# A change to a kernel

A Trainium2 kernel in raw Bass. Each change is traced through the code before it is run; then its result is given, and at the end why.

## The inputs

From the reference program:

~~~python
kernel_name = 'mk_macaron_d1_jaxref_r4_01ad4f'
~~~

The reference program's inputs, by name, type and shape:

~~~text
L0_attn_hidden_states: float32 [2, 2048, 256]
L0_attn_Wq: float32 [512, 256]
L0_attn_bq: float32 [512]
L0_attn_Wk: float32 [512, 256]
L0_attn_bk: float32 [512]
L0_attn_Wv: float32 [512, 256]
L0_attn_bv: float32 [512]
L0_attn_Wo: float32 [256, 512]
L0_attn_bo: float32 [256]
L0_ffn_w_gate: float32 [704, 256]
L0_ffn_w_up: float32 [704, 256]
L0_ffn_w_down: float32 [256, 704]
~~~

## The kernel

This version passes the check below. Parts that the changes do not touch are left out, as marked.

~~~python
from contextlib import ExitStack
import numpy as np
import concourse.bass as bass
from concourse import mybir
F32 = mybir.dt.float32
F32R = mybir.dt.float32r
ALU = mybir.AluOpType
ACT = mybir.ActivationFunctionType
AX_X = mybir.AxisListType.X
P = 128
BLOCK = 16
SIX = 6.0
# ... lines 13 to 18 left out
def macaron_kernel(nc, x_in, wq, bq, wk, bk, wv, bv, wo, bo, w_gate, w_up, w_down, out):
    T, D = x_in.shape
    I = w_gate.shape[0]
    E = wq.shape[0]
    B = 2
    S = T // B
    NT = T // P
    NS = S // P
    KD = D // P
    KE = E // P
    G = 2 * I
# ... lines 30 to 33 left out
    HK = I // P
    HR = I - HK * P
    NG = S // 512
    QT = 4
    NQ = NT // QT
    HQ = NQ // B
    CH = NS
# ... lines 41 to 43 left out
    NL = D + 2
    ROOT = float(np.sqrt(D))
    SCALE = 1.0 / float(np.sqrt(D))
    LEAD = 4
# ... lines 48 to 51 left out
    with ctx:
        def sb(name, shape, dt=F32, at=ctx):
            return at.enter_context(nc.sbuf_tensor(name, shape, dt))
# ... lines 55 to 66 left out
        nv = sb("nv", [P, KD, NL + D], F32R)
# ... lines 68 to 72 left out
        nmean = sb("nmean", [P, NT])
# ... lines 74 to 120 left out
        k_hi = sb("k_hi", [P, KD, S], F32R, at=att)
        k_lo = sb("k_lo", [P, KD, S], F32R, at=att)
        q_hi = sb("q_hi", [P, KD, QT * P], F32R, at=att)
        q_lo = sb("q_lo", [P, KD, QT * P], F32R, at=att)
        top = sb("top", [P, QT * P], at=att)
        plain = ExitStack()
        s_ring = sb("s_ring", [P, RING, QT * P], at=plain)
        plain.close()
        sb("slots_ahead_of_xk", [P, RING - 4, QT * P], at=plain)
        xk = sb("xk", [P, NS, D], at=plain)
        plain.close()
        sb("slots_ahead_of_xn", [P, RING - 2, QT * P], at=plain)
# ... lines 133 to 139 stand in the diff
        xv = sb("xv", [P, NS, 2 * D], F32R, at=att)
        m2 = sb("m2", [P, QT], at=att)
        mr = sb("mr", [P, QT], at=att)
# ... lines 143 to 147 left out
        bank_b = ps("bank_b", [P, 512])
# ... lines 149 to 154 left out
        dn = bank_b[:, 0:D]
# ... lines 156 to 158 left out
        woT_bank = (bank_b[:], bank2[:, 0, :])
        nv_bank = bank_b[:]
# ... lines 161 to 170 left out
        wc = {k: sem("w_" + k) for k in ("amax", "up", "neg", "inv", "y", "y_pool", "abs", "rnd", "grid", "q", "T", "hi",
                                         "sub", "lo")}
        aw = {k: sem("aw_" + k) for k in ("bcast", "bk", "row", "row_s", "woT", "woT_s", "m", "m_hi", "m_sub", "m_lo", "nv", "nv_hi",
# ... lines 174 to 185 left out
        T_done, hi_done, sub_done, lo_done = sem("T_done"), sem("hi_done"), sem("sub_done"), sem("lo_done")
        vector_lo, late_hi, late_lo = sem("vector_lo"), sem("late_hi"), sem("late_lo")
        dn_done, down_done, x_new, x_last = sem("dn_done"), sem("down_done"), sem("x_new"), sem("x_last")
# ... lines 189 to 192 left out
        xt_done, xvhi_done, xvlo_done, ones_set = sem("xt_done"), sem("xvhi_done"), sem("xvlo_done"), sem("ones_set")
        last_set, half_done, ahi_done, alo_done = sem("last_set"), sem("half_done"), sem("ahi_done"), sem("alo_done")
        asub_done, proj_done = sem("asub_done"), sem("proj_done")
        q_done, qhi_done, qlo_done, xb_done = sem("q_done"), sem("qhi_done"), sem("qlo_done"), sem("xb_done")
        s_done, evac_done, top_done, topT_done, m_done = (sem("s_done"), sem("evac_done"), sem("top_done"),
# ... lines 198 to 201 left out
        phi_done, plo_done, pv_done, ri_done, x_att = (sem("phi_done"), sem("plo_done"), sem("pv_done"),
                                                       sem("ri_done"), sem("x_att"))
# ... lines 204 to 223 left out
        def product_lowers(f, k):
            whole = sum(by_product(0, j) for j in range(-LEAD, NT)) if f else 0
            return whole + sum(by_product(f, j) for j in range(-LEAD, k + 1))
        def whole(f, k):
# ... lines 228 to 238 left out
        def negatives(f, k):
            before = sum(whole(0, j) for j in range(NT)) if f else 0
            return before + sum(whole(f, j) for j in range(k + 1))
# ... lines 242 to 247 left out
        def vector_lowers(f, k):
            whole = sum(by_vector(0, j) for j in range(NT)) if f else 0
            return whole + sum(by_vector(f, j) for j in range(k + 1))
# ... lines 251 to 254 left out
        def yabs_of(f, k, lo, hi):
            return yabs_sb[:, lo:hi] if early(k) or f and (at(k, 0) or at(k, 1)) else yabs[:, lo:hi]
# ... lines 257 to 259 left out
            return (bank5[:, 3:5, :], bank2[:], bank5[:, 2:4, :], bank2[:])[g]
        def query_bank(n, e):
            if e == 0:
# ... lines 263 to 268 stand in the diff
        def sums_slot(m):
            if m == HQ - 1:
                return (CH * HQ + 12) % RING
            return (CH * NQ if m >= NQ - 2 else CH * (m + 2) + 2) % RING
        def sums_hi(m, kd):
            return p_lo[:, sums_slot(m) + kd, :]
        def sums_lo(m, kd):
            return p_lo[:, sums_slot(m) + KD + kd, :]
        def out_bank(m, a):
            if m == NQ - 1:
                return (bank_b[:], bank5[:, 3, :], bank5[:, 4, :], bank5[:, 3, :])[a]
            return (bank2[:, 0, :], bank_b[:])[a % 2]
        def score_buf(n, c):
            return s_ring[:, (CH * n + c) % RING, :]
        def lower_buf(n, c):
            return p_lo[:, (CH * n + c) % RING, :]
        def upper_buf(n, c):
# ... lines 286 to 291 stand in the diff
            return isinstance(c, int) and c == value
        def part(c):
            return 0 if hidden(c) else I, Z if ahead(c) else I
        def weight_groups():
            for j in range(0, GT, 4):
                tiles = range(j, min(j + 4, GT))
                cols = slice(j * P, (tiles[-1] + 1) * P)
# ... lines 299 to 309 left out
        def group_bank(n, hi_dst):
            if n < G1:
                return (bank4[:, 0, :], bank4[:, 1, :], bank_b[:])[n % 3][:, 0:hi_dst.shape[1]]
# ... lines 313 to 353 left out
        def _(pool):
# ... lines 355 to 426 left out
            def value_weights_less_last():
                pool.wait_ge(wv_in, 16)
                nc.gpsimd.tensor_tensor(out=wv_d[:], in0=wv_s[:], in1=wv_s[:, :, D - 1:D].to_broadcast([P, KE, D]),
                                        op=ALU.subtract).then_inc(aw["wv_d"], 1)
# ... lines 431 to 434 left out
            def ffn_step(f):
                def residual(t, par):
                    pool.wait_ge(down_done, (NT - 1) * f + t + 1)
# ... lines 438 to 444 left out
                def scaled_by_pool(k):
                    lo = 0 if whole(f, k) else I
# ... lines 447 to 509 left out
            def p_lower(n, c):
                pool.wait_ge(phi_done, CH * n + c + 1)
                nc.gpsimd.tensor_tensor(out=lower_buf(n, c), in0=score_buf(n, c), in1=upper_buf(n, c).bitcast(F32),
                                        op=ALU.subtract).then_inc(plo_done, 1)
            def add_bias(t):
# ... lines 515 to 520 left out
                nc.gpsimd.tensor_tensor(out=x[:, t, :], in0=x[:, t, :], in1=bias_row[:],
                                        op=ALU.add).then_inc(xb_done, 1)
            def keys_normalised(g):
                pool.wait_ge(o_nmr, NG + g + 1)
                if g:
                    pool.wait_ge(kT_done, NG + g)
                else:
                    pool.wait_ge(pv_done, CH * (HQ - 2) + 12)
                for a in range(4):
                    t = NS + 4 * g + a
# ... lines 531 to 553 stand in the diff
                    if n != HQ and c in (5, 7, 9, 11):
                        add_bias(QT * (n - 1) + (c - 5) // 2)
                    if n == HQ - 1 and c == 14:
                        keys_normalised(0)
                    if n == NQ - 1 and c == 3:
                        inverse_std(n - 3)
                if n == HQ:
                    for a in range(QT):
                        add_bias(QT * (n - 1) + a)
                    for g in range(NG):
                        sum_inputs_normalised(g)
                if n == 1:
                    output_std(NG * B - 1)
                if n == HQ - 1:
                    keys_normalised(1)
                if 3 <= n < NQ - 1:
                    inverse_std(n - 3)
            p_lower(NQ - 1, 0)
            second_ffn(-5, 1)
            for c in range(1, 4):
                p_lower(NQ - 1, c)
# ... lines 575 to 600 left out
        def _(dve):
# ... lines 602 to 638 left out
            def weight_grid(i):
# ... lines 640 to 650 left out
                nc.vector.scalar_tensor_tensor(out=wgrid[:, i % 2, :], in0=wabs_i, scalar=ROUND, in1=wrnd[:],
                                               op0=ALU.max, op1=ALU.subtract).then_inc(wc["grid"], 1)
# ... lines 653 to 666 left out
            def ffn_step(f):
# ... lines 668 to 674 left out
                def scales(k, par):
                    lo, hi = part(k)
# ... lines 677 to 697 left out
                def to_grid(k):
                    lo, hi = part(k)
# ... lines 700 to 709 left out
                    nc.vector.scalar_tensor_tensor(out=grid[:, lo:hi], in0=abs_k, scalar=ROUND,
                                                   in1=rounded[:, lo:hi], op0=ALU.max,
                                                   op1=ALU.subtract).then_inc(grid_done, 1)
                def scaled(k):
                    lo, hi = part(k)
# ... lines 715 to 753 left out
                def lower(k, par):
# ... lines 755 to 759 left out
                    nc.vector.tensor_tensor(out=T_hi[HR:P, par, HK + KD, :], in0=bank[HR:P, HK + KD, :],
                                            in1=T_hi[HR:P, par, HK + KD, :].bitcast(F32),
                                            op=ALU.subtract).then_inc(vector_lo, 1)
                def lower_late(k, par):
                    bank = T_bank(k).rearrange("p a (n t) -> p (a n) t", t=P)
                    dve.wait_ge(late_hi, 2 * f + k - NT + 3)
                    nc.vector.tensor_tensor(out=T_lo[:, par, 0:4, :], in0=bank[:, 0:4, :],
                                            in1=T_hi[:, par, 0:4, :].bitcast(F32),
                                            op=ALU.subtract).then_inc(late_lo, 1)
# ... lines 769 to 771 left out
                    nc.vector.tensor_tensor(out=T_hi[HR:P, par, HK + KD, :], in0=bank[HR:P, HK + KD, :],
                                            in1=T_hi[HR:P, par, HK + KD, :].bitcast(F32),
                                            op=ALU.subtract).then_inc(late_lo, 1)
# ... lines 775 to 824 left out
            def keys_lower(b, g):
                dve.wait_ge(khi_done, b * NG + (g + 1))
                cols = slice(g * 512, (g + 1) * 512)
                nc.vector.tensor_tensor(out=k_lo[:, :, cols], in0=keys_bank(b, g), in1=k_hi[:, :, cols].bitcast(F32),
                                        op=ALU.subtract).then_inc(klo_done, 1)
            def queries_lower(n, e):
                dve.wait_ge(qhi_done, KD * n + e + 1)
# ... lines 832 to 842 stand in the diff
                if kd == 0:
                    dve.wait_ge(pv_done, CH * m + 15)
                nc.vector.tensor_tensor(out=sums_lo(m, kd), in0=sum_bank[:, kd, :],
                                        in1=sums_hi(m, kd).bitcast(F32), op=ALU.subtract).then_inc(alo_done, 1)
# ... lines 847 to 853 stand in the diff
                    other = score_buf(n, 0)
# ... lines 855 to 862 stand in the diff
            def shift_of(n):
                r = r_all[:, QT * n:QT * (n + 1)]
# ... lines 865 to 870 left out
                nc.vector.tensor_tensor(out=shift[:], in0=mr[:], in1=r, op=ALU.subtract).then_inc(sh_done, 1)
            def shifted(n, c):
                dve.wait_ge(spread_done, n + 1)
                dve.wait_ge(evac_done, CH * n + c + 1)
                p = score_buf(n, c)
                nc.vector.tensor_tensor(out=p, in0=p, in1=shift_bank, op=ALU.subtract).then_inc(diff_done, 1)
            def inverse_sum(n, a):
                dve.wait_ge(proj_done, QT * n + a + 1)
                nc.vector.reciprocal(rinv[:, a:a + 1], out_bank(n, a)[:, D + 1:D + 2]).then_inc(ri_done, 1)
            def new_x(n, a):
                t = QT * n + a
                dve.wait_ge(ri_done, t + 1)
                nc.vector.scalar_tensor_tensor(out=x[:, t, :], in0=out_bank(n, a)[:, 0:D], scalar=rinv[:, a:a + 1],
                                               in1=x[:, t, :], op0=ALU.mult, op1=ALU.add).then_inc(x_att, 1)
            def finish(n, *which):
                if which[0] == 0:
                    if n:
                        dve.wait_ge(x_att, QT * n)
                    dve.wait_ge(xb_done, QT * (n + 1))
                inverse_sum(n, which[0])
                for a in which[1:]:
# ... lines 892 to 897 stand in the diff
                for a in range(2 if g == NG - 1 else 4):
                    t = NS + 4 * g + a
                    nc.vector.tensor_scalar(out=xn[:, a, :], in0=x[:, t, :], scalar1=nmean[:, t:t + 1],
# ... lines 901 to 909 left out
            dve.wait_ge(x_new, NT - 1)
            dve.wait_ge(aw["rows_s"], 2)
# ... lines 912 to 920 stand in the diff
                    maximum(n - 1)
                    shift_of(n - 1)
# ... lines 923 to 931 left out
                    finish(n - 2, 0, 1)
# ... lines 933 to 936 left out
                    finish(n - 2, 2, 3)
# ... lines 938 to 946 left out
                    for c in range(8):
                        running_top(n, c)
                        if c + 12 < CH:
                            shifted(n - 1, c + 12)
                    sums_lower(n - 1, 0)
# ... lines 952 to 965 stand in the diff
                queries_lower(n, 0)
                maximum(n - 1)
                shift_of(n - 1)
# ... lines 969 to 976 stand in the diff
                    sums_lower(n - 2, 0)
                    sums_lower(n - 2, 1)
                    running_top(n, 0)
                    running_top(n, 1)
                    shifted(n - 1, 3)
                    finish(n - 2, 0, 1)
                    shifted(n - 1, 4)
                    finish(n - 2, 2, 3)
                    ahead_by, done = 3, 2
                for c in range(done, CH):
                    running_top(n, c)
# ... lines 988 to 994 left out
            n = NQ - 1
# ... lines 996 to 1011 left out
            finish(n - 1, 2, 3)
# ... lines 1013 to 1029 left out
            to_grid(0)
            scaled(1)
            second_product(2)
# ... lines 1033 to 1040 stand in the diff
        def _(act):
            act.wait_ge(half_set, 1)
            nc.scalar.activation(warm[:], mhalf[:, 0:1], ACT.Silu)
            act.wait_ge(ident_done, 1)
            nc.scalar.activation(neg_ident[:], ident[:], ACT.Copy, scale=-1.0).then_inc(neg_set, 1)
            nc.scalar.activation(nv[:, KD - 1, D:NL], ident[:, P - 2:P], ACT.Copy).then_inc(last_set, 1)
            def upper_group(n):
                _, hi_dst, lo_dst, _ = groups[n]
                act.wait_ge(wc["T"], n + 1)
                nc.scalar.activation(hi_dst, group_bank(n, hi_dst), ACT.Copy).then_inc(wc["hi"], 1)
            def lower_group(n):
                _, hi_dst, lo_dst, _ = groups[n]
                act.wait_ge(wc["sub"], n + 1)
                nc.scalar.activation(lo_dst, group_bank(n, hi_dst), ACT.Copy).then_inc(wc["lo"], 1)
# ... lines 1055 to 1097 left out
            def nv_upper():
                act.wait_ge(aw["nv"], KD)
# ... lines 1100 to 1143 left out
            def keys_upper(b, g):
                act.wait_ge(kT_done, b * NG + (g + 1))
                if b:
                    act.wait_ge(s_done, CH * HQ)
# ... lines 1148 to 1153 left out
            def keys_normalised_rest():
                act.wait_ge(o_nmr, 2 * NG)
                act.wait_ge(kT_done, 2 * NG - 1)
# ... lines 1157 to 1160 left out
            def sums_upper(m, kd):
                if kd == 0:
                    act.wait_ge(half_done, m + 1)
                    act.wait_ge(pv_done, CH * m + 14)
                else:
                    act.wait_ge(pv_done, CH * (m + 1))
                if m == NQ - 1:
                    act.wait_ge(proj_done, QT * m)
                nc.scalar.activation(sums_hi(m, kd), sum_bank[:, kd, :], ACT.Copy).then_inc(ahi_done, 1)
            def sums_rest(m, kd):
                act.wait_ge(asub_done, kd + 1)
                nc.scalar.activation(sums_lo(m, kd), sum_bank[:, kd, :], ACT.Copy).then_inc(alo_done, 1)
            def new_statistics(t):
                act.wait_ge(x_att, t + 1 if t < NT - QT else NT)
                statistics(t, NT + t)
            def ffn_step(f):
                def absolute(k):
                    lo, hi = part(k)
                    if last(k):
                        act.wait_ge(y_done, scaled_apart(f, k))
                        nc.scalar.activation(silu[:], z[:, lo:hi], ACT.Abs, scale=ROUND).then_inc(abs_done, 1)
# ... lines 1182 to 1185 left out
                    if f and at(k, 2):
                        act.wait_ge(x_att, NT)
                    if f == 0 and at(k, 0):
                        act.wait_ge(aw["row_s"], 1)
                    nc.scalar.activation(yabs_of(f, k, lo, hi), y[:, lo:hi], ACT.Abs, scale=ROUND).then_inc(abs_done, 1)
                def down_out(t, par):
# ... lines 1192 to 1194 left out
                    nc.scalar.activation(down[:, par, :], dn, ACT.Copy, scale=0.5).then_inc(down_done, 1)
# ... lines 1196 to 1347 left out
            def queries_upper(n):
                if n:
                    act.wait_ge(s_done, CH * n)
                for e in range(KD):
                    act.wait_ge(q_done, KD * n + e + 1)
                    nc.scalar.activation(q_hi[:, e, :], query_bank(n, e), ACT.Identity, bias=bqk[:, e:e + 1],
                                         scale=1.0).then_inc(qhi_done, 1)
            def sum_inputs_upper(b, g):
# ... lines 1356 to 1362 stand in the diff
                nc.scalar.activation(xv[:, 4 * g:4 * g + 4, 0:D - 1], of[:, :, 0:D - 1], ACT.Copy).then_inc(xvhi_done, 1)
            def evacuate(n, c):
                g = CH * n + c
                act.wait_ge(s_done, g + 1)
                if g >= RING:
                    act.wait_ge(pv_done, g - RING + 1)
                if n == HQ and c < 2:
                    act.wait_ge(kT_done, B * NG)
                if n % HQ != 1 and n >= 2 and c == 2:
                    act.wait_ge(proj_done, QT * (n - 1))
                if n == HQ and c == 12:
# ... lines 1374 to 1379 stand in the diff
                p = score_buf(n, c)
                nc.scalar.activation(p, p, ACT.Exp, scale=SCALE).then_inc(exp_done, 1)
            def p_upper(n, c):
                g = CH * n + c
                act.wait_ge(exp_done, g + 1)
                if g >= PR:
                    act.wait_ge(pv_done, g - PR + 1)
                else:
                    act.wait_ge(kT_done, NG)
                    act.wait_ge(xvlo_done, NG)
                nc.scalar.activation(upper_buf(n, c), score_buf(n, c), ACT.Copy).then_inc(phi_done, 1)
# ... lines 1391 to 1393 left out
            for edge, value in ((D, 1.0), (2 * D, 0.0)):
                nc.scalar.activation(xv[:, :, edge - 1:edge], mhalf[:, 0:NS].unsqueeze(2), ACT.Copy,
                                     scale=-2.0 * value).then_inc(ones_set, 1)
            bias_rows()
            sum_inputs_upper(0, 0)
# ... lines 1399 to 1411 left out
            for n in range(1, NQ):
                if n == HQ:
# ... lines 1414 to 1427 left out
                    exponential(n - 1, 6)
                    keys_upper(1, 2)
                    p_upper(n - 1, 6)
                    keys_normalised_rest()
                    exponential(n - 1, 7)
                    p_upper(n - 1, 7)
                    keys_upper(1, 3)
                    for c in range(8, 10):
                        exponential(n - 1, c)
                        p_upper(n - 1, c)
                    for c in range(8):
                        if c + 10 < CH:
                            exponential(n - 1, c + 10)
                            p_upper(n - 1, c + 10)
                        evacuate(n, c)
                        if c in (3, 6):
                            new_statistics(QT * (n - 2) + c // 3 - 1)
                    sums_upper(n - 1, 0)
                    sums_upper(n - 1, 1)
                    evacuate(n, 8)
                    sum_inputs_upper(1, 0)
# ... lines 1449 to 1466 stand in the diff
                    exponential(n - 1, 1)
                    evacuate(n, 0)
                    sums_upper(n - 2, 0)
                    sums_upper(n - 2, 1)
                    p_upper(n - 1, 1)
                    evacuate(n, 1)
                for c in range(0 if n % HQ == 1 else 2, CH):
                    if n == NQ - 1 and c >= 9:
                        evacuate(n, c)
# ... lines 1476 to 1488 stand in the diff
            normalise(0)
            p_upper(n - 1, CH - 1)
            exponential(n, 0)
            absolute(-4)
            p_upper(n, 0)
            normalise(1)
            sums_upper(n - 1, 0)
            exponential(n, 1)
            sums_upper(n - 1, 1)
            p_upper(n, 1)
            for c in range(2, 4):
                exponential(n, c)
                p_upper(n, c)
# ... lines 1502 to 1505 left out
            for c in range(4, 9):
                exponential(n, c)
                p_upper(n, c)
# ... lines 1509 to 1538 left out
        def _(pe):
            def transpose(dst, src):
                return nc.tensor.transpose(dst, src, ident[:])
            def transpose_to(dst, src, first):
                return nc.tensor.matmul(dst, lhsT=src, rhs=ident[:], is_transpose=True, start=first, stop=True,
                                        skip_group_check=True)
# ... lines 1545 to 1558 left out
            def key_query_lower():
                pe.wait_ge(aw["m_hi"], 1)
                nc.tensor.matmul(m_bank, lhsT=neg_ident[:], rhs=m_hi[:].rearrange("p a d -> p (a d)"), start=False,
                                 stop=True, skip_group_check=True).then_inc(aw["m_sub"], 1)
# ... lines 1563 to 1569 left out
            def query_bias():
# ... lines 1571 to 1573 left out
                for n, col in enumerate(cols):
                    last = nc.tensor.matmul(bq_sum[:, n:n + 1], lhsT=col, rhs=one, start=n == 0, stop=True,
                                            skip_group_check=True)
# ... lines 1577 to 1584 left out
            def value_output_product(dt):
# ... lines 1586 to 1588 left out
                product(nv_bank[:, dt * D:(dt + 1) * D], wv_d[:, :, dt * P:(dt + 1) * P], woT,
                        dt == 0).then_inc(aw["nv"], 1)
            def value_output_lower():
                pe.wait_ge(aw["nv_hi"], 1)
                nc.tensor.matmul(nv_bank.rearrange("p (a d) -> p a d", d=D), lhsT=neg_ident[:], rhs=nv[:, :, 0:D],
                                 start=False, stop=True, skip_group_check=True).then_inc(aw["nv_sub"], 1)
# ... lines 1595 to 1599 left out
            def weight_lower(n):
                _, hi_dst, _, _ = groups[n]
                pe.wait_ge(wc["hi"], n + 1)
                nc.tensor.matmul(group_bank(n, hi_dst), lhsT=neg_ident[:], rhs=hi_dst, start=False, stop=True,
                                 skip_group_check=True).then_inc(wc["sub"], 1)
# ... lines 1605 to 1607 left out
            def transpose_group(n):
                srcs, hi_dst, _, pieces = groups[n]
                pe.wait_ge(wc["q"], pieces)
                if n < G1:
                    if n >= 3:
                        pe.wait_ge(wc["lo"], n - 2)
# ... lines 1614 to 1617 left out
                elif n == G1 + 2:
                    pe.wait_ge(wc["lo"], n - 1)
# ... lines 1620 to 1626 left out
            def gate_up(par, part):
                lo, hi = ((0, 512), (512, 1024), (1024, G))[part]
                terms = [(T, kd, w) for kd in range(KD)
# ... lines 1630 to 1637 left out
            def project_down_first(par, dn):
                terms = [(k, half) for k in range(HK) for half in (0, D)]
# ... lines 1640 to 1642 left out
            def project_down_rest(par, dn):
                terms = [(T_hi, HK + KD, HK, half) for half in (0, D)] + [(T_lo, k, k, 0) for k in range(HK)]
# ... lines 1645 to 1648 left out
            def transpose_chain(f, c):
# ... lines 1650 to 1654 left out
                for m, (n, col) in enumerate(cols):
# ... lines 1656 to 1658 left out
            def chain_lower(f, c, par):
                pe.wait_ge(hi_done, number(f, c))
                if hidden(c):
                    for bank in range(2):
                        last = nc.tensor.matmul(bank2[:, bank, :], lhsT=neg_ident[:],
                                                rhs=T_hi[:, par, 4 * bank:4 * bank + 4, :],
                                                start=False, stop=True, skip_group_check=True)
                else:
                    last = nc.tensor.matmul(bank2[:, 1, P:3 * P], lhsT=neg_ident[:],
                                            rhs=T_hi[:, par, HK:HK + KD, :],
                                            start=False, stop=True, skip_group_check=True)
                last.then_inc(sub_done, 1)
            def sums_subtracted(m, kd):
                pe.wait_ge(ahi_done, KD * m + kd + 1)
# ... lines 1673 to 1696 stand in the diff
                else:
                    pe.wait_ge(lo_done, product_lowers(f, k))
            def ffn_step(f):
                def step(c, par):
# ... lines 1701 to 1713 left out
                    if extra and c == 0:
                        transpose_group(G1 + 2)
                        pe.wait_ge(wc["lo"], G1 + 2)
                    if f and c == 0:
                        for kd in range(KD):
                            sums_subtracted(NQ - 1, kd)
                        pe.wait_ge(x_att, NT - QT)
# ... lines 1721 to 1732 left out
                    if f and c == 0:
                        project(NQ - 1, 0, 1, 2)
# ... lines 1735 to 1742 left out
                        weight_lower(G1 + 1)
                    if gated and c >= 0:
                        gate_up(1 - par, 2)
# ... lines 1746 to 1751 stand in the diff
                            pe.wait_ge(wc["lo"], len(groups))
                        pe.wait_ge(hi_done, number(f, c))
                        project_down_first(par, dn)
# ... lines 1755 to 1766 left out
                def down_late(par, dn):
                    pe.wait_ge(late_hi, 2 * f + par + 1)
                    if par == 0:
                        pe.wait_ge(down_done, (NT - 1) * f + NT - 2)
# ... lines 1771 to 1776 left out
                def down_late_rest(par, dn):
                    terms = [(T_lo, k, k, 0) for k in range(HK)] + [(T_hi, HK + KD, HK, half) for half in (0, D)]
# ... lines 1779 to 1824 left out
            pe.wait_ge(wc["lo"], G1)
# ... lines 1826 to 1835 left out
            rounds(0, -2)
            def queries(n, *halves):
                b, g = n // HQ, n % HQ
# ... lines 1839 to 1846 stand in the diff
                terms = [(m, kk, kd) for kd in range(KD)
                         for m, kk in ((m_hi, k_hi), (m_hi, k_lo), (m_lo, k_hi))]
                for e in halves or range(KD):
                    if n == 0 and e == 1:
                        pe.wait_ge(x_last, 1)
                    for i, (m, kk, kd) in enumerate(terms):
# ... lines 1853 to 1877 stand in the diff
                last.then_inc(topT_done, 1)
            def spread_shift(n):
                pe.wait_ge(sh_done, n + 1)
                if n:
                    pe.wait_ge(diff_done, CH * n)
                else:
                    pe.wait_ge(klo_done, NG)
                for a in range(QT):
                    last = transpose_to(shift_bank[:, a * P:(a + 1) * P],
                                        shift[:, a:a + 1].to_broadcast([P, P]), a == 0)
                last.then_inc(spread_done, 1)
            def weighted_half(n, c, kd, *parts):
                cols = slice(kd * P, (kd + 1) * P)
                for first in parts:
                    of, p = ((cols, upper_buf(n, c)), (slice(D + kd * P, D + (kd + 1) * P), upper_buf(n, c)),
                             (cols, lower_buf(n, c)))[first]
                    last = nc.tensor.matmul(sum_bank[:, kd, :], lhsT=xv[:, c, of], rhs=p,
                                            start=c == 0 and first == 0, stop=c == CH - 1 and first == 2,
                                            skip_group_check=True)
                if 2 in parts:
                    if kd:
                        last.then_inc(pv_done, 1)
                    elif c == CH - 1:
                        last.then_inc(half_done, 1)
            def wait_weighted(n, c):
                pe.wait_ge(phi_done, CH * n + c + 1)
                if n == 0 and c == 0:
                    pe.wait_ge(xvlo_done, NG)
                    pe.wait_ge(ones_set, 2)
                if n == HQ and c % 4 == 0:
                    pe.wait_ge(xvlo_done, NG + c // 4 + 1)
            def weighted_sum(n, c):
                wait_weighted(n, c)
                for kd in range(KD):
                    if c == 0 and n:
                        pe.wait_ge(alo_done, KD * (n - 1) + kd + 1)
# ... lines 1914 to 1932 left out
            scores(0, 0)
            pe.wait_ge(aw["rows_s"], 2)
            transpose_keys(0, 2)
            scores(0, 1)
            pe.wait_ge(klo_done, 2)
            transpose_keys(0, 3)
            for c in range(2, CH):
                scores(0, c)
# ... lines 1941 to 1953 stand in the diff
                            if c == 0:
                                project(n - 2, 2, 3)
                    for c in range(7):
                        scores(n, c)
                        weighted_sum(n - 1, c + 8)
                    scores(n, 7)
                    weighted_last(n - 1)
                    scores(n, 8)
                    project(n - 1, 0, 1)
                    scores(n, 9)
                    project(n - 1, 2, 3)
                    for c in range(10, CH):
                        scores(n, c)
# ... lines 1967 to 1978 stand in the diff
                            summed += 1
                    elif c == 0:
                        weighted_last(n - 2)
                    elif c == 1:
# ... lines 1983 to 1986 left out
                    elif 3 <= c < CH - 1 and c not in alone:
                        weighted_sum(n - 1, summed)
                        summed += 1
# ... lines 1990 to 1995 stand in the diff
                    weighted_pair(n - 1)
                    queries(n + 1)
                elif n + 1 < NQ:
# ... lines 1999 to 2001 left out
                    spread_shift(n)
                    weighted_sum(n - 1, CH - 2)
            n = NQ - 1
# ... lines 2005 to 2008 left out
            spread_shift(n)
# ... lines 2010 to 2015 left out
            chain_lower(1, -4, 0)
            weighted_sum(n, 2)
# ... lines 2018 to 2023 stand in the diff
            weighted_sum(n, 5)
            transpose_chain(1, -3)
# ... lines 2026 to 2028 left out
            pe.wait_ge(diff_done, CH * NQ)
# ... lines 2030 to 2067 left out
~~~

## The check

Each version is built for the chip and then run in the instruction-level simulator with its race detector on. The run must end, and the outputs must be finite and agree with the reference within bounds. A version can fail by a data race, a semaphore race, a deadlock, NaN or inf, wrong values, a read of memory that it has not written, or a refusal by the build. The simulator fills memory that was never written with NaN and refuses most reads of bytes that still belong to an earlier tile.

## Change 1, to the kernel above

~~~diff
--- before.py
+++ after.py
@@ -133,7 +133,7 @@
         xn = sb("xn", [P, 4, D], at=plain)
         plain.close()
         sb("slots_ahead_of_xt", [P, 14, QT * P], at=plain)
-        xt = sb("xt", [P, 8, D], at=plain)
+        xt = sb("xt", [P, 12, D], at=plain)
         plain.close()
         p_lo = sb("p_lo", [P, RING, QT * P], F32R, at=att)
         p_hi = sb("p_hi", [P, PR, QT * P], F32R, at=att)
@@ -263,6 +263,8 @@
                 return bank5[:, 0, :]
             return bank2[:, 1, :] if n else bank5[:, 1, :]
         def top_bank(n):
+            if n in (0, HQ, NQ - 1):
+                return bank_b[:]
             return bank2[:, 1, :] if n == HQ - 1 else bank5[:, 1, :]
         def keys_input(b, g, a):
             return xn[:, a, :] if b else xk[:, 4 * g + a, :]
@@ -286,6 +288,12 @@
             return p_hi[:, (CH * n + c) % PR, :]
         def score_bank(c):
             return bank5[:, c % 2, :]
+        def xt_group(g):
+            return xt[:, 4 * (g % 3):4 * (g % 3) + 4, :]
+        def from_ring(n, c):
+            return n == 0 and c < CH - 1 or n == HQ and 8 <= c < CH - 1
+        def from_bank_first(n, c):
+            return c == CH - 1 and n in (0, HQ - 1, HQ, NQ - 1)
         def tops(n, c):
             return (CH - 1) * n + c
         def at(c, value):
@@ -531,23 +539,18 @@
                     nc.gpsimd.tensor_scalar(out=xn[:, a, :], in0=x[:, t, :], scalar1=nmean[:, t:t + 1],
                                             scalar2=rstd[:, t:t + 1], op0=ALU.add,
                                             op1=ALU.mult).then_inc(xk2_done, 1)
-            def sum_inputs_lower(g):
-                pool.wait_ge(xvhi_done, g + 1)
-                t = slice(4 * g, 4 * g + 4)
-                nc.gpsimd.tensor_tensor(out=xv[:, t, D:2 * D - 1], in0=xk[:, t, 0:D - 1],
-                                        in1=xv[:, t, 0:D - 1].bitcast(F32), op=ALU.subtract).then_inc(xvlo_done, 1)
             def sum_inputs_normalised(g):
                 if g < 2:
                     pool.wait_ge(pv_done, CH * (HQ - 1) + 14)
+                elif g == 2:
+                    pool.wait_ge(pv_done, CH * HQ)
                 else:
-                    pool.wait_ge(xvlo_done, NG + g - 1)
+                    pool.wait_ge(xvlo_done, NG + 1)
                 for a in range(4):
                     t = NS + 4 * g + a
-                    nc.gpsimd.tensor_scalar(out=xt[:, 4 * (g % 2) + a, :], in0=x[:, t, :], scalar1=nmean[:, t:t + 1],
+                    nc.gpsimd.tensor_scalar(out=xt_group(g)[:, a, :], in0=x[:, t, :], scalar1=nmean[:, t:t + 1],
                                             scalar2=rstd[:, t:t + 1], op0=ALU.add,
                                             op1=ALU.mult).then_inc(xt_done, 1)
-            for g in range(NG):
-                sum_inputs_lower(g)
             for n in range(1, NQ):
                 for c in range(CH):
                     p_lower(n - 1, c)
@@ -832,11 +835,11 @@
                 nc.vector.scalar_tensor_tensor(out=q_lo[:, e, :], in0=query_bank(n, e), scalar=bqk[:, e:e + 1],
                                                in1=q_hi[:, e, :].bitcast(F32), op0=ALU.add,
                                                op1=ALU.subtract).then_inc(qlo_done, 1)
-            def sum_inputs_lower(g):
-                dve.wait_ge(xvhi_done, NG + g + 1)
+            def sum_inputs_lower(b, g):
+                dve.wait_ge(xvhi_done, NG * b + g + 1)
                 t = slice(4 * g, 4 * g + 4)
-                of = slice(4 * (g % 2), 4 * (g % 2) + 4)
-                nc.vector.tensor_tensor(out=xv[:, t, D:2 * D - 1], in0=xt[:, of, 0:D - 1],
+                of = xt_group(g) if b else xk[:, t, :]
+                nc.vector.tensor_tensor(out=xv[:, t, D:2 * D - 1], in0=of[:, :, 0:D - 1],
                                         in1=xv[:, t, 0:D - 1].bitcast(F32), op=ALU.subtract).then_inc(xvlo_done, 1)
             def sums_lower(m, kd):
                 dve.wait_ge(ahi_done, KD * m + kd + 1)
@@ -847,7 +850,10 @@
             def running_top(n, c):
                 if c == 0:
                     return
-                dve.wait_ge(evac_done, CH * n + c + 1)
+                if from_bank_first(n, c):
+                    dve.wait_ge(s_done, CH * n + c + 1)
+                else:
+                    dve.wait_ge(evac_done, CH * n + c + 1)
                 if c == 1:
                     if n:
                         dve.wait_ge(topT_done, n)
@@ -855,8 +861,8 @@
                 else:
                     dve.wait_ge(top_done, tops(n, c) - 1)
                     other = top[:]
-                nc.vector.tensor_tensor(out=top[:], in0=score_bank(c) if n else score_buf(n, c), in1=other,
-                                        op=ALU.max).then_inc(top_done, 1)
+                nc.vector.tensor_tensor(out=top[:], in0=score_buf(n, c) if from_ring(n, c) else score_bank(c),
+                                        in1=other, op=ALU.max).then_inc(top_done, 1)
             def maximum(n):
                 dve.wait_ge(topT_done, n + 1)
                 nc.vector.reduce_max(m2[:], top_bank(n).rearrange("p (a k) -> p a k", k=P), AX_X).then_inc(m_done, 1)
@@ -892,6 +898,17 @@
                     inverse_sum(n, a)
                     new_x(n, a - 1)
                 new_x(n, which[-1])
+            def finish_last(n):
+                dve.wait_ge(x_att, QT * n)
+                dve.wait_ge(xb_done, QT * (n + 1))
+                inverse_sum(n, 0)
+                inverse_sum(n, 1)
+                new_x(n, 1)
+                new_x(n, 0)
+                inverse_sum(n, 2)
+                new_x(n, 2)
+                inverse_sum(n, 3)
+                new_x(n, 3)
             def keys_normalised(g):
                 dve.wait_ge(o_nmr, NG + g + 1)
                 dve.wait_ge(kT_done, NG + g)
@@ -912,9 +929,15 @@
             for t in range(QT):
                 row_term(t)
             row_terms_whole(0)
+            sum_inputs_lower(0, 0)
             keys_lower(0, 2)
+            running_top(0, 1)
             keys_lower(0, 3)
-            for c in range(1, CH):
+            running_top(0, 2)
+            for g in range(1, NG):
+                sum_inputs_lower(0, g)
+                running_top(0, g + 2)
+            for c in range(NG + 2, CH):
                 running_top(0, c)
             for n in range(1, NQ):
                 if n == HQ:
@@ -952,14 +975,15 @@
                     sums_lower(n - 1, 1)
                     running_top(n, 8)
                     finish(n - 1, 0, 1)
+                    sum_inputs_lower(1, 0)
                     running_top(n, 9)
-                    sum_inputs_lower(0)
                     finish(n - 1, 2, 3)
+                    sum_inputs_lower(1, 1)
                     running_top(n, 10)
-                    sum_inputs_lower(1)
+                    sum_inputs_lower(1, 2)
                     running_top(n, 11)
                     running_top(n, 12)
-                    sum_inputs_lower(2)
+                    sum_inputs_lower(1, 3)
                     for c in range(13, CH):
                         running_top(n, c)
                     continue
@@ -969,8 +993,6 @@
                 queries_lower(n, 1)
                 shifted(n - 1, 0)
                 shifted(n - 1, 1)
-                if n == HQ + 1:
-                    sum_inputs_lower(3)
                 ahead_by, done = 2, 0
                 if n % HQ != 1:
                     shifted(n - 1, 2)
@@ -1033,8 +1055,7 @@
             to_grid(1)
             scales(2, 0)
             second_lower(0, 0)
-            finish(n, 0, 1, 2)
-            finish(n, 3)
+            finish_last(n)
             second_product(3)
             ffn_rounds(second_ffn, 1)
         @block.scalar
@@ -1356,7 +1377,7 @@
                 if b:
                     act.wait_ge(xt_done, 4 * (g + 1))
                     act.wait_ge(pv_done, CH * HQ)
-                    of = xt[:, 4 * (g % 2):4 * (g % 2) + 4, :]
+                    of = xt_group(g)
                 else:
                     act.wait_ge(xk_done, 4 * (g + 1))
                     of = xk[:, 4 * g:4 * g + 4, :]
@@ -1374,6 +1395,8 @@
                     act.wait_ge(proj_done, QT * n)
                 if n == HQ + 1 and c == 0:
                     act.wait_ge(xvlo_done, 2 * NG)
+                if from_bank_first(n, c):
+                    act.wait_ge(top_done, tops(n, c))
                 nc.scalar.activation(score_buf(n, c), score_bank(c), ACT.Copy).then_inc(evac_done, 1)
             def exponential(n, c):
                 act.wait_ge(diff_done, CH * n + c + 1)
@@ -1449,18 +1472,15 @@
                     evacuate(n, 9)
                     sum_inputs_upper(1, 1)
                     evacuate(n, 10)
-                    new_statistics(QT * (n - 2) + 2)
+                    sum_inputs_upper(1, 2)
                     evacuate(n, 11)
                     evacuate(n, 12)
-                    sum_inputs_upper(1, 2)
+                    sum_inputs_upper(1, 3)
                     evacuate(n, 13)
                     evacuate(n, 14)
                     evacuate(n, 15)
-                    new_statistics(QT * (n - 2) + 3)
                     continue
                 queries_upper(n)
-                if n == HQ + 1:
-                    sum_inputs_upper(1, 3)
                 if n % HQ != 1:
                     exponential(n - 1, 0)
                     p_upper(n - 1, 0)
@@ -1476,13 +1496,19 @@
                         exponential(n - 1, c)
                         if c != 13 and c < CH - 1:
                             p_upper(n - 1, c if c < 13 else c - 1)
+                    elif c < 2:
+                        exponential(n - 1, c)
+                        evacuate(n, c)
+                        p_upper(n - 1, c)
                     else:
                         exponential(n - 1, c)
                         p_upper(n - 1, c)
                         evacuate(n, c)
                     if n == 1 and c in (4, 7):
                         statistics(NT - 2 + (c - 4) // 3, NT - 2 + (c - 4) // 3)
-                    if n >= 2 and c in (4, 7, 10, 13):
+                    if n == HQ + 1 and c >= 4 and c % 2 == 0:
+                        new_statistics(QT * (n - 2) - 2 + (c - 4) // 2)
+                    elif n >= 2 and n != HQ + 1 and c in (4, 7, 10, 13):
                         new_statistics(QT * (n - 2) + (c - 4) // 3)
             n = NQ - 1
             p_upper(n - 1, CH - 2)
@@ -1673,24 +1699,27 @@
                 nc.tensor.matmul(sum_bank[:, kd, :], lhsT=neg_ident[:], rhs=sums_hi(m, kd), start=False, stop=True,
                                  skip_group_check=True).then_inc(asub_done, 1)
             def project(m, *which):
-                pe.wait_ge(ahi_done, KD * (m + 1))
-                pe.wait_ge(alo_done, KD * (m + 1))
                 if m == 0:
                     pe.wait_ge(last_set, 1)
                     pe.wait_ge(down_done, NT - 1)
-                for a in which:
-                    if m == NQ - 1:
-                        pe.wait_ge(x_att, QT * m + (a if a == 3 else 0))
-                    elif m or a >= 2:
-                        pe.wait_ge(x_att, QT * m + a - 1)
-                    q = slice(a * P, (a + 1) * P)
-                    terms = [(sums_hi, 1, 0, NL), (sums_lo, 1, 0, NL), (sums_hi, 1, NL, NL + D),
-                             (sums_hi, 0, 0, D), (sums_lo, 0, 0, D), (sums_hi, 0, NL, NL + D)]
-                    for i, (part, kd, lo, hi) in enumerate(terms):
-                        last = nc.tensor.matmul(out_bank(m, a)[:, 0:hi - lo], lhsT=part(m, kd)[:, q],
-                                                rhs=nv[:, kd, lo:hi], start=i == 0, stop=i == len(terms) - 1,
-                                                skip_group_check=True)
-                    last.then_inc(proj_done, 1)
+                for kd in range(KD):
+                    whole = m == NQ - 1 or kd == KD - 1
+                    pe.wait_ge(ahi_done, KD * (m + 1) if whole else KD * m + kd + 1)
+                    pe.wait_ge(alo_done, KD * (m + 1) if whole else KD * m + kd + 1)
+                    for a in which:
+                        if kd == 0 and m == NQ - 1:
+                            pe.wait_ge(x_att, QT * m + (1 if a == 3 else 0))
+                        elif kd == 0 and (m or a >= 2):
+                            pe.wait_ge(x_att, QT * m + a - 1)
+                        q = slice(a * P, (a + 1) * P)
+                        width = NL if kd == KD - 1 else D
+                        terms = [(sums_hi, 0, width), (sums_hi, NL, NL + D), (sums_lo, 0, width)]
+                        for i, (part, lo, hi) in enumerate(terms):
+                            last = nc.tensor.matmul(out_bank(m, a)[:, 0:hi - lo], lhsT=part(m, kd)[:, q],
+                                                    rhs=nv[:, kd, lo:hi], start=kd == 0 and i == 0,
+                                                    stop=kd == KD - 1 and i == 2, skip_group_check=True)
+                        if kd == KD - 1:
+                            last.then_inc(proj_done, 1)
             def wait_lowered(f, k):
                 if by_vector(f, k):
                     pe.wait_ge(vector_lo, vector_lowers(f, k))
@@ -1746,6 +1775,7 @@
                     if hidden(c):
                         if f and c == 0:
                             project(NQ - 1, 3)
+                            pe.wait_ge(x_att, QT * (NQ - 1) + 2)
                         if f or c:
                             pe.wait_ge(down_done, (NT - 1) * f + c)
                         else:
@@ -1839,8 +1869,8 @@
                 pe.wait_ge(klo_done, b * NG + g + 1)
                 if n == HQ:
                     pe.wait_ge(m_done, HQ)
-                elif n == 1:
-                    pe.wait_ge(evac_done, CH - 1)
+                elif n and n % HQ == 1:
+                    pe.wait_ge(evac_done, CH * n - 1)
                 elif n:
                     pe.wait_ge(top_done, tops(n - 1, CH - 2))
                 cols = slice(g * QT * P, (g + 1) * QT * P)
@@ -1853,25 +1883,43 @@
                         last = nc.tensor.matmul(query_bank(n, e), lhsT=m[:, kd, e * P:(e + 1) * P],
                                                 rhs=kk[:, kd, cols], start=i == 0, stop=i == len(terms) - 1)
                     last.then_inc(q_done, 1)
-            def scores(n, c):
-                pe.wait_ge(qlo_done, KD * n + 1 if c == 0 else KD * (n + 1))
+            def scores_half(n, c, kd):
+                if c < 2:
+                    pe.wait_ge(qlo_done, KD * n + kd + 1)
+                t = slice(c * P, (c + 1) * P)
+                for i, (kk, q) in enumerate(((k_hi, q_hi), (k_hi, q_lo), (k_lo, q_hi))):
+                    last = nc.tensor.matmul(score_bank(c), lhsT=kk[:, kd, t], rhs=q[:, kd, :],
+                                            start=kd == 0 and i == 0, stop=kd == KD - 1 and i == 2,
+                                            skip_group_check=True)
+                if kd == KD - 1:
+                    last.then_inc(s_done, 1)
+            def wait_scores(n, c):
                 pe.wait_ge(klo_done, NG + NG if n >= HQ else c // 4 + 1)
-                if c == 1 and n and n != HQ:
+                if c == 1 and n % HQ == 1:
+                    pe.wait_ge(evac_done, CH * n)
+                elif c == 1 and n and n != HQ:
                     pe.wait_ge(m_done, n)
                 if c >= 2:
                     pe.wait_ge(evac_done, CH * n + c - 1)
-                if c >= 3 and n:
+                if c >= 3 and not from_ring(n, c - 2):
                     pe.wait_ge(top_done, tops(n, c - 2))
-                t = slice(c * P, (c + 1) * P)
-                terms = [(kk, q, kd) for kd in range(KD)
-                         for kk, q in ((k_hi, q_hi), (k_hi, q_lo), (k_lo, q_hi))]
-                for i, (kk, q, kd) in enumerate(terms):
-                    if c == 0 and i == 3:
-                        pe.wait_ge(qlo_done, KD * (n + 1))
-                    last = nc.tensor.matmul(score_bank(c), lhsT=kk[:, kd, t], rhs=q[:, kd, :],
-                                            start=i == 0, stop=i == len(terms) - 1)
-                last.then_inc(s_done, 1)
+            def scores(n, c):
+                wait_scores(n, c)
+                for kd in range(KD):
+                    scores_half(n, c, kd)
+            def scores_pair(n):
+                wait_scores(n, 0)
+                scores_half(n, 0, 0)
+                spread_shift(n - 1)
+                wait_scores(n, 1)
+                scores_half(n, 1, 0)
+                scores_half(n, 0, 1)
+                scores_half(n, 1, 1)
             def transpose_top(n):
+                if n == 0:
+                    pe.wait_ge(down_done, NT - 1)
+                elif n in (HQ, NQ - 1):
+                    pe.wait_ge(x_att, QT * (n if n == HQ else n - 1))
                 pe.wait_ge(top_done, tops(n, CH - 1))
                 for a in range(QT):
                     last = transpose_to(top_bank(n)[:, a * P:(a + 1) * P], top[:, a * P:(a + 1) * P], a == 0)
@@ -1941,13 +1989,13 @@
             queries(1, 0)
             transpose_top(0)
             queries(1, 1)
-            spread_shift(0)
             for n in range(1, NQ):
                 if n == HQ:
                     project(n - 2, 0, 1)
                     for g, last_c in ((1, 3), (2, 6), (3, 8)):
                         pe.wait_ge(klo_done, NG + g)
-                        pe.wait_ge(qlo_done, KD * (n + 1))
+                        if g == 1:
+                            pe.wait_ge(qlo_done, KD * n + 1)
                         transpose_keys(1, g)
                         for c in range({1: 0, 2: 3, 3: 6}[g], last_c):
                             weighted_sum(n - 1, c)
@@ -1967,12 +2015,14 @@
                     queries(n + 1, 0)
                     transpose_top(n)
                     queries(n + 1, 1)
-                    spread_shift(n)
                     continue
                 alone = SCORES_ALONE.get(n, ())
                 summed = 0
+                if n % HQ == 1:
+                    scores_pair(n)
                 for c in range(CH):
-                    scores(n, c)
+                    if n % HQ != 1 or c >= 2:
+                        scores(n, c)
                     if n % HQ == 1:
                         if 2 <= c < CH - 1:
                             weighted_sum(n - 1, summed)
@@ -1990,6 +2040,7 @@
                 if n == HQ - 1:
                     weighted_sum(n - 1, CH - 4)
                     transpose_top(n)
+                    pe.wait_ge(evac_done, CH * HQ)
                     transpose_keys(1, 0)
                     weighted_sum(n - 1, CH - 3)
                     spread_shift(n)
@@ -2018,6 +2069,7 @@
             project(n - 1, 2, 3)
             weighted_sum(n, 3)
             wait_lowered(1, -4)
+            pe.wait_ge(evac_done, CH * NQ)
             gate_up(0, 0)
             gate_up(0, 1)
             weighted_sum(n, 4)
~~~

### Trace

1. The hunks, in order.
- `xt` grows from 8 to 12 tiles.
- `top_bank` gives `bank_b` for n = 0, HQ, NQ-1.
- New helpers: `xt_group`, `from_ring`, `from_bank_first`.
- Pool loses `sum_inputs_lower`, and its waits for `xt` change.
- DVE takes both halves of `sum_inputs_lower`. `running_top` chooses its source and wait. `finish_last` is new, and the DVE order for n = 0 and HQ changes.
- Act: `evacuate` waits on `top_done`; the order of `sum_inputs_upper`, `new_statistics` and c < 2 changes.
- PE: `project` goes kd-outer; one x_att wait is added; the waits of `queries` change; `scores` is split and `scores_pair` added; `transpose_top` waits; the `qlo_done` wait narrows; evac waits are added.

2. Sizes. `CH` = 16 and the uses of `NG` give S = 2048, NT = 32, NQ = 8, HQ = 4, D = 256, KD = 2. RING is not printed, but `evacuate(HQ, c<2)` guarding `xn` at slots RING-2.. fits 64 % RING = RING-2, so RING = 22. Then `sums_slot(3)` = 76 % 22 = 10, guarded at c = 12, agrees.

3. `xt`. It now covers slots 14..19 (was 14..17), below 22. Slots 18 and 19 last held g = 62 and 63, that is (3,14) and (3,15). Does g = 2 overwrite them early? `pool.wait_ge(pv_done, CH * HQ)` is 64, so both were consumed. Groups 0 and 1 hold slots 14..17 (g = 58..61), and 62 covers them. Group 3 reuses group 0 after `xvlo_done` 5, which implies `xvhi_done` 5, so both readers are finished. Scores of n = 4 use slots 20, 21, 0..13; (5,0) takes slot 14 and waits `xvlo_done` 8. No overlap with sums at 10..13.

4. `xk` is now read by DVE instead of Pool. Its reuse is p_hi slots 0..3 and ring slots 18..21. `p_upper(0,0)` waits `xvlo_done` NG, and evacuate(1,2), slot 18, follows it on Act. The new c < 2 order puts only slots 16 and 17 ahead of p_upper. Closed.

5. n = 0 on DVE: top(0,1) needs evac 2, from scores(0,1), which needs klo 1. keys_lower(0,3) follows it; `transpose_keys(0,3)` needs only klo 2. scores(0,8) needs klo 3 and scores(0,12) klo 4, both made before top(0,2) and top(0,3). `evacuate(0,15)` waits top_done 15, which needs `sum_inputs_lower(0,3)` and so `xvhi_done` 4. The Act lines placing `sum_inputs_upper(0,1..3)` are left out; no cycle is visible.

6. Bank-first top. For n in 0, 3, 4, 7 DVE reads bank5[1] after `s_done`, then Act reads after `top_done` tops(n,15). So evac_done 16(n+1) implies both reads. The Trainium skill's PSUM page makes even read against read on one bank × quadrant an error, and this wait separates them. Next writers: scores(1,1) and scores(5,1) wait `evac_done, CH * n`; after n = 3, `transpose_keys(1, 0)` has the new wait 64; after n = 7, `gate_up(0, 0)` waits 128. For n = 1, 2, 5, 6 the old evac wait remains before top_bank = bank5[1].

7. Ring top for n = 4, c = 8..14: it waits evac_done and reads score_buf, which is shifted only behind `spread_done` 5, and that follows all tops of n = 4. `queries(5)` waits evac_done 79, covering c = 14 in bank5[0]. Good.

8. bank_b as top bank. n = 0: down_done 31, the same guard project(0) uses. n = 4: x_att 16, so project(3) results are read. n = 7: x_att 24; could project(6,1) be in bank_b already? Act runs `sums_upper(6,·)` after exponential(7,0), which needs spread_shift(7), hence maximum(7). So project(6) comes after. Projects 0 and 4 likewise follow the spread.

9. `scores_pair(1)`: half (0,0) needs qlo_done 3, which also frees bank5[0]. DVE reaches maximum(0) and shift_of(0) after queries_lower(1,0), so spread is not circular. (1,1) needs evac 16; the kd = 1 halves need qlo 4. s_done still rises (n,0), then (n,1). For n = 5, spread needs diff_done 64, made in n = 4.

10. n = HQ flow. Pool g = 3 needs xvlo 5; DVE makes it after finish(3,0,1), which needs project(3,0,1), after scores(4,8). Act: evac 8, upper(1,0), evac 9, upper(1,1), evac 10, upper(1,2), evac 11, evac 12, upper(1,3), evac 13. DVE's lower(1,3) comes after top(4,12), before top(4,15), so evac(4,15) has no cycle.

11. `project`. kd = 0 starts the bank with D columns; kd = 1 writes D+2. Are columns D and D+1 stale? The skill's PSUM page says `first_mm` clears bits over the whole bank and a clear bit means overwrite, so they are written fresh, then summed. a = 0, 1 (and 2 for m = 7) lie in distinct banks. For m = 7 bank5[3] or [4] may be a sum bank, but `whole` keeps the complete ahi/alo wait at kd = 0. For smaller m, bank2[0] and bank_b are not sum banks. Waits for a = 1 or 3 placed before a = 0 or 2 completes refer only to earlier results, so no cycle.

12. `finish_last`: new_x(1) runs first, so x_att 29 frees bank5[3] for a = 3. new_x(0) gives 30, which the added wait `QT * (NQ - 1) + 2` requires before dn enters bank_b. ri_done is 30 before new_x(1). new_statistics of the last four wait NT, so order does not matter.

13. Narrowed `qlo_done` 9 before `transpose_keys(1,1)`. Does keys_bank touch bank2[1], query half 1? Its body is left out, but project(2,0,1) uses bank2[0] just before with no wait shown, and the new evac wait points to bank5[0:2]; 9 frees bank5[0].

14. Statistics: 8, 9 at n = 4, then 10..15 at n = 5 (c = 4..14), then 16 at n = 6. None is missed; Pool's inverse_std(2) at n = 5 only waits later.

15. Forecast: no fault found. The riskiest new access is DVE's read of bank5[1] beside Act's evacuation, closed by `act.wait_ge(top_done, tops(n, c))` and the evac waits after it. Doubt remains over hidden Act order at n = 0 and keys_bank.

Verdict before the run: it passes the check (chance of passing: 80 in 100).

### Result

The version passed the check. It also gave the right result on a Trainium2 chip.

## Why change 1 passed

A near version failed with a data race:

~~~text
PsumBankConflict: PSUM bank conflict (core 0): PE WRITE(bank_b) and the earlier DVE READ(bank_b) both use PSUM bank 7, partitions 0-31, and nothing orders them: the earlier instruction is DVE instruction #817 and engine PE is only synchronized with DVE instructions through #816.
[cut]
~~~

From that version to this one:

~~~diff
--- before.py
+++ after.py
@@ -1776,4 +1776,5 @@
                         if f and c == 0:
                             project(NQ - 1, 3)
+                            pe.wait_ge(x_att, QT * (NQ - 1) + 2)
                         if f or c:
                             pe.wait_ge(down_done, (NT - 1) * f + c)
~~~

The place most easily broken is `bank_b` at the start of the second FFN. It holds `out_bank(NQ - 1, 0)`, and `dn = bank_b[:, 0:D]` is written next by `project_down_first(par, dn)`.

Before the change, DVE ran `finish(n, 0, 1, 2)`, and `project(NQ - 1, 3)` waited for `x_att` 28 + 3 = 31. That count covered the read of `bank_b` by `new_x(n, 0)`. Now `finish_last` runs `new_x(n, 1)` first (`x_att` 29) and `new_x(n, 0)` second (30), while the projection waits only for 28 + 1 = 29, enough for `bank5[:, 3, :]`. The added `pe.wait_ge(x_att, QT * (NQ - 1) + 2)` waits for 30 before `dn` is written.

The near version lacks only that line. Its message names a PE write and an earlier DVE read of `bank_b`, with PE synchronized through #816 but not #817. Likely #816 is `new_x(n, 1)` and #817 is `new_x(n, 0)`; the message prints neither name.

The rule comes from the message: two engines' accesses to one PSUM bank and quadrant (here bank 7, partitions 0-31) must be ordered. The PSUM page of the Trainium skill agrees, by bank × quadrant, and says the chip raises a collision error when they overlap. This version was right on the chip; the near version on a chip is not run.

The trace in hindsight. The forecast was right. Step 12 decided it: `x_att` is 29 after `new_x(1)`, 30 after `new_x(0)`, and the added wait of 28 + 2 = 30 stands before `dn`.

Step 15 ranks the `bank5` read as riskiest; the near run puts a conflict at `bank_b`, which step 12 had closed.

Step 2 infers RING = 22 from a guard; that equation alone also allows 33 or 66. Step 5 rests on left-out Act order, step 11 on unprinted sum banks, and step 13 guesses what `keys_bank` uses. The result settles that the hidden Act order causes no hang and that the narrowed `qlo_done` wait of 9 brings no race in the checked run.

To carry over. When consumers that share one counting semaphore are reordered and a wait on it is lowered, recount which PSUM read each value now covers, and check the next writer of every bank that the old, higher wait also protected.
